# A change to a kernel

A Trainium2 kernel in Tile. Each change is traced through the code before it is run; then its result is given, and at the end why.

## The inputs

The reference program's inputs, by name, type and shape:

~~~text
L0_attn_hidden_states: float32 [8, 512, 128]
L0_attn_Wq: float32 [128, 128]
L0_attn_Wk: float32 [128, 128]
L0_attn_Wv: float32 [128, 128]
L0_attn_Wg: float32 [128, 128]
L0_attn_Wo: float32 [128, 128]
L0_attn_lepe_w: float32 [128, 1, 5]
L0_attn_lepe_b: float32 [128]
L0_ffn_shared_gate: float32 [256, 128]
L0_ffn_shared_up: float32 [256, 128]
L0_ffn_shared_down: float32 [128, 256]
L0_ffn_gate_w: float32 [8, 128, 256]
L0_ffn_up_w: float32 [8, 128, 256]
L0_ffn_down_w: float32 [8, 256, 128]
L0_ffn_router_w: float32 [8, 128]
L0_ffn_routing_bias: float32 [8]
~~~

## The kernel

This version passes the check below. Parts that the changes do not touch are left out, as marked.

~~~python
from contextlib import ExitStack
import concourse.bass as bass
import concourse.tile as tile
from concourse import mybir
from concourse.masks import make_identity
from concourse._compat import with_exitstack
F32 = mybir.dt.float32
AF = mybir.ActivationFunctionType
ALU = mybir.AluOpType
AX = mybir.AxisListType
PSUM = bass.MemoryType.PSUM
P = 128
NB = 8
S = 512
C = S // P
D = 128
H = 8
DK = D // H
KL = 5
PAD = KL // 2
E = 8
I = 256
NI = I // P
EPS = 1e-5
VW = D + H
NG = 2
GB = NB // NG
GC = GB * C
GT = GC * P
# ... lines 30 to 35 stand in the diff
    tc: tile.TileContext,
    x: bass.AP,
    wq: bass.AP,
    wkv: bass.AP,
    wg: bass.AP,
    wo: bass.AP,
    lepe_w: bass.AP,
    lepe_b: bass.AP,
    sh_gate: bass.AP,
    sh_up: bass.AP,
    sh_down: bass.AP,
    gate_w: bass.AP,
    up_w: bass.AP,
    down_w: bass.AP,
    router_w: bass.AP,
    router_b: bass.AP,
    rope_f: bass.AP,
    rope_t: bass.AP,
    head_mask: bass.AP,
    before: bass.AP,
    out: bass.AP,
):
    nc = tc.nc
    I32 = mybir.dt.int32
# ... lines 60 to 73 stand in the diff
    rw_sb = const.tile([P, E], F32, tag="rw", name="rw_sb")
    rb_sb = const.tile([P, E], F32, tag="rb", name="rb_sb")
    sgw = const.tile([P, I], F32, tag="sgw", name="sgw")
    suw = const.tile([P, I], F32, tag="suw", name="suw")
    sdw = const.tile([P, NI, D], F32, tag="sdw", name="sdw")
    load_x(0)
    nc.scalar.dma_start(rw_sb, router_w)
    nc.scalar.dma_start(rb_sb, router_b.partition_broadcast(P))
    nc.scalar.dma_start(sgw, sh_gate)
    nc.scalar.dma_start(suw, sh_up)
    nc.scalar.dma_start(sdw, sh_down.rearrange("(k p) d -> p k d", p=P))
    for b in range(1, NB):
        load_x(b)
    wx = const.tile([P, E, EW], F32, tag="wx", name="wx")
    nc.sync.dma_start(wx[:, :, 0:I], gate_w.rearrange("e p i -> p e i"))
    nc.sync.dma_start(wx[:, :, I : 2 * I], up_w.rearrange("e p i -> p e i"))
    for k in range(NI):
        nc.sync.dma_start(
            wx[:, :, 2 * I + k * D : 2 * I + (k + 1) * D],
            down_w[:, k * P : (k + 1) * P, :].rearrange("e p d -> p e d"),
        )
    wxf = wx.rearrange("p e w -> p (e w)")
    wq_sb = const.tile([P, D], F32, tag="wq", name="wq_sb")
    wqr_sb = const.tile([P, D], F32, tag="wqr", name="wqr_sb")
    wkv_sb = const.tile([P, 2 * D], F32, tag="wkv", name="wkv_sb")
    wg_sb = const.tile([P, D], F32, tag="wg", name="wg_sb")
    wo_sb = const.tile([P, D], F32, tag="wo", name="wo_sb")
    lw_sb = const.tile([P, KL], F32, tag="lw", name="lw_sb")
    lb_sb = const.tile([P, 1], F32, tag="lb", name="lb_sb")
    ropef_sb = const.tile([P, 2, S], F32, tag="ropef", name="ropef_sb")
    ropet_sb = const.tile([P, 2, C, DK], F32, tag="ropet", name="ropet_sb")
    hmask_sb = const.tile([P, VW], F32, tag="hmask", name="hmask_sb")
    before_sb = const.tile([P, E, E], F32, tag="before", name="before_sb")
    for dst, src in (
        (before_sb, before.rearrange("p (e j) -> p e j", e=E)),
        (wkv_sb, wkv), (wq_sb, wq), (wg_sb, wg), (wo_sb, wo), (lw_sb, lepe_w), (lb_sb, lepe_b),
        (ropet_sb, rope_t), (ropef_sb, rope_f), (hmask_sb, head_mask),
    ):
        nc.sync.dma_start(dst, src)
    ident = const.tile([P, P], F32, tag="ident", name="ident")
    make_identity(nc, ident)
    ones = const.tile([P, P], F32, tag="ones", name="ones")
    nc.gpsimd.memset(ones, 1.0)
    neghalf = const.tile([P, C], F32, tag="neghalf", name="neghalf")
    nc.gpsimd.memset(neghalf, -0.5)
    ahead = const.tile([P, P], F32, tag="ahead", name="ahead")
    nc.gpsimd.memset(ahead, -1.0)
    nc.gpsimd.affine_select(
        out=ahead, in_=ahead, pattern=[[-1, P]], base=0, channel_multiplier=1,
        compare_op=ALU.is_ge, fill=0.0,
    )
    F16 = mybir.dt.float16
    def iota(name, shape, pattern, base=0, channel=0, dt=F32):
        t = const.tile(shape, dt, tag=name, name=name)
        nc.gpsimd.iota(
            t, pattern=pattern, base=base, channel_multiplier=channel,
            allow_small_or_imprecise_dtypes=True,
        )
        return t
    place = iota("place", [P, P], [[1, P]], dt=F16)
    tiles = iota("tiles", [P, NT], [[1, NT]], dt=F16)
    starts = iota("starts", [P, NT], [[P, NT]])
    token = iota("token", [P, K2, GC], [[0, K2], [P, GC]], channel=1, dt=F16)
    first = iota("first", [P, E, GC], [[-1, E], [0, GC]], base=E)
# ... lines 138 to 208 stand in the diff
        def t3(name):
            return rt.tile(shape, F32, tag=name, name=f"{name}_{u}")
        def t2(name, n=GC, bufs=1, dt=F32):
            return rt.tile([P, n], dt, tag=name, name=f"{name}_{u}", bufs=bufs)
        def over_e(t):
# ... lines 214 to 638 stand in the diff
    fr = np.arange(S, dtype=np.float32)[:, None] * inv.astype(np.float32)[None, :]
    cos = np.cos(np.concatenate([fr, fr], axis=-1)).astype(np.float32)
    sin = np.sin(np.concatenate([-fr, fr], axis=-1)).astype(np.float32)
    rope_f = np.stack([np.tile(cos.T, (H, 1)), np.tile(sin.T, (H, 1))], axis=1)
    rope_t = np.stack(
        [t.reshape(C, P, DK).transpose(1, 0, 2) for t in (cos, sin)], axis=1
    )
    head = np.arange(D) // DK
    scale = np.float32(DK ** -0.5)
    mask = np.concatenate(
        [head[:, None] == head[None, :], head[:, None] == np.arange(H)[None, :]], axis=1
    ).astype(np.float32) * scale
    lower = (np.arange(E)[None, :] < np.arange(E)[:, None]).astype(np.float32).reshape(1, E * E)
    before = np.tile(lower, (P, 1))
    return {"rope_f": rope_f, "rope_t": rope_t, "head_mask": mask, "before": before}
def kernel(**inputs):
    import numpy as _np
    import concourse.bacc as _bacc
    import concourse.tile as _tile
    from concourse import mybir as _mybir
    from concourse.bass_utils import run_bass_kernel_spmd as _run
    a = {k: _np.asarray(v) for k, v in inputs.items()}
    at, ff = "L0_attn_", "L0_ffn_"
    given = {
        "x": a[at + "hidden_states"],
        "wq": a[at + "Wq"].T,
        "wkv": _np.concatenate([a[at + "Wk"].T, a[at + "Wv"].T], axis=1),
        "wg": a[at + "Wg"].T,
        "wo": a[at + "Wo"].T,
        "lepe_w": a[at + "lepe_w"].reshape(D, KL),
        "lepe_b": a[at + "lepe_b"].reshape(D, 1),
        "sh_gate": a[ff + "shared_gate"].T,
        "sh_up": a[ff + "shared_up"].T,
        "sh_down": a[ff + "shared_down"].T,
        "gate_w": a[ff + "gate_w"],
        "up_w": a[ff + "up_w"],
        "down_w": a[ff + "down_w"],
        "router_w": a[ff + "router_w"].T,
        "router_b": a[ff + "routing_bias"],
        **_shape_constants(),
    }
    nc = _bacc.Bacc("TRN2", target_bir_lowering=False, num_devices=1)
    arrays, args = {}, []
    for name, v in given.items():
        v = _np.ascontiguousarray(v)
        arrays[f"in_{name}_dram"] = v
        args.append(
            nc.dram_tensor(
                f"in_{name}_dram", v.shape, _mybir.dt.from_np(v.dtype), kind="ExternalInput"
            ).ap()
        )
    args.append(
        nc.dram_tensor("out_0_dram", (NB, S, D), _mybir.dt.float32, kind="ExternalOutput").ap()
    )
    with _tile.TileContext(nc) as tc:
# ... lines 694 to 696 left out
~~~

## The check

Each version is built for the chip and then run in the instruction-level simulator with its race detector on. The run must end, and the outputs must be finite and agree with the reference within bounds. A version can fail by a data race, a semaphore race, a deadlock, NaN or inf, wrong values, a read of memory that it has not written, or a refusal by the build. The simulator fills memory that was never written with NaN and refuses most reads of bytes that still belong to an earlier tile. Tile gives a tile its slot at its first write; tiles of one tag take their slots in the order in which the code first writes them, while other ready work may be reordered; a deadlock over slots is found when the kernel is built.

## Change 1, to the kernel above

~~~diff
--- before.py
+++ after.py
@@ -30,6 +30,138 @@
 K2 = 2
 NT = K2 * GC + E - 1
 EW = 2 * I + NI * D
+class Order:
+    def __init__(self):
+        self.t = {"PE": 0.0, "DVE": 0.0, "ACT": 0.0, "POOL": 0.0, "SP": 0.0}
+        self.ready, self.used, self.rings, self.open = {}, {}, {}, set()
+        self.mark = 0.0
+        self.table = None
+    def ring(self, tag, pool, bufs, shape):
+        self.rings[tag] = [pool, bufs, shape, []]
+    def free_at(self, tag):
+        _, bufs, _, names = self.rings[tag]
+        if len(names) < bufs:
+            return 0.0
+        old = names[-bufs]
+        if old in self.open:
+            return None
+        return max(self.used.get(old, 0.0), self.ready.get(old, 0.0))
+    def take(self, tag, name):
+        pool, bufs, shape, names = self.rings[tag]
+        at = self.free_at(tag)
+        assert at is not None, (tag, name)
+        t = pool.tile(shape, F32, tag=tag, name=name)
+        names.append(t.tensor.name)
+        self.open.add(t.tensor.name)
+        self.used[t.tensor.name] = at
+        return t
+    def free(self, *tiles):
+        for t in tiles:
+            self.open.remove(t.tensor.name)
+    def note(self, eng, op, a, k):
+        aps = [v for v in list(a) + list(k.values()) if isinstance(v, bass.AP)]
+        out, ins = aps[0], aps[1:]
+        if k.get("out") is not None:
+            out = k["out"]
+            ins = [v for v in aps if v is not out]
+        for v in k.values():
+            if isinstance(v, bass.IndirectOffsetOnAxis):
+                ins.append(v.ap)
+        n = 1
+        for d in out.shape[1:]:
+            n *= d
+        lag = 0.15
+        if eng == "PE":
+            if op == "transpose":
+                cost = 0.125
+            elif ins[0].dtype != F32:
+                cost = 0.08
+            else:
+                cost = max(0.25, 0.00168 * n)
+        elif op == "dma_start":
+            cost, lag = 0.08, 2.2
+        elif op == "indirect_dma_start":
+            cost, lag = 1.25, 1.6
+        elif eng == "DVE":
+            cost = 0.13 + 0.00105 * n
+            if op == "bn_stats":
+                cost = 0.2
+            elif op == "bn_aggr":
+                cost = 0.08
+            elif op == "scalar_tensor_tensor":
+                cost += 0.08
+            elif op == "tensor_reduce":
+                cost = 0.36 if ins[0].shape[-1] > 1 else 0.25
+        elif eng == "ACT":
+            cost = 0.16 + 0.00083 * n
+            f = a[2] if op == "activation" and len(a) > 2 else None
+            if f in (AF.Silu, AF.Sigmoid) and f != self.table:
+                cost += 1.3
+                self.table = f
+        else:
+            cost = 1.03 if op == "tensor_tensor" else 0.2
+        start = self.t[eng]
+        for v in ins:
+            start = max(start, self.ready.get(v.tensor.name, 0.0))
+        o = out.tensor.name
+        start = max(start, self.used.get(o, 0.0))
+        end = start + cost
+        self.t[eng] = end
+        self.ready[o] = max(self.ready.get(o, 0.0), end + lag)
+        for v in ins:
+            nm = v.tensor.name
+            self.used[nm] = max(self.used.get(nm, 0.0), end + 0.1)
+        self.mark = max(self.mark, end + lag)
+class Eng:
+    def __init__(self, order, engine, name):
+        self.order, self.engine, self.name = order, engine, name
+    def __getattr__(self, op):
+        f = getattr(self.engine, op)
+        def call(*a, **k):
+            r = f(*a, **k)
+            self.order.note(self.name, op, a, k)
+            return r
+        return call
+class Want:
+    def __init__(self, *tags, on=(), gate=None, mark=True, queue=None):
+        self.tags, self.on, self.gate, self.mark, self.queue = tags, on, gate, mark, queue
+class Lane:
+    def __init__(self, rank, gen):
+        self.rank, self.gen, self.want, self.marked = rank, gen, Want(), 0.0
+    def at(self, order):
+        w = self.want
+        if w.gate is not None and not w.gate():
+            return None
+        t = self.marked if w.mark else 0.0
+        for tag in w.tags:
+            f = order.free_at(tag)
+            if f is None:
+                return None
+            t = max(t, f)
+        for v in w.on:
+            t = max(t, order.ready.get(v.tensor.name, 0.0))
+        if w.queue:
+            t = max(t, order.t[w.queue] - 2.0)
+        return t
+    def step(self, order):
+        order.mark = 0.0
+        self.want = next(self.gen, None)
+        self.marked = order.mark
+        return self.want is not None
+def run_lanes(order, lanes):
+    while lanes:
+        now = order.t["PE"]
+        best = None
+        for lane in lanes:
+            t = lane.at(order)
+            if t is None:
+                continue
+            key = (max(t, now), lane.rank)
+            if best is None or key < best[0]:
+                best = (key, lane)
+        assert best is not None
+        if not best[1].step(order):
+            lanes.remove(best[1])
 @with_exitstack
 def kernel_body(
     ctx: ExitStack,
@@ -60,14 +192,20 @@
     ctx.enter_context(tc.manual_schedule())
     const = ctx.enter_context(tc.tile_pool(name="const", bufs=1))
     keep = ctx.enter_context(tc.tile_pool(name="keep", bufs=1))
-    work = ctx.enter_context(tc.tile_pool(name="work", bufs=3))
+    work = ctx.enter_context(tc.tile_pool(name="work", bufs=1))
     rt = ctx.enter_context(tc.tile_pool(name="rt", bufs=1))
-    ex = ctx.enter_context(tc.tile_pool(name="ex", bufs=3))
     dram = ctx.enter_context(tc.tile_pool(name="dram", bufs=1, space=bass.MemoryType.DRAM))
-    ps_gu = ctx.enter_context(tc.tile_pool(name="ps_gu", bufs=2, space=PSUM))
-    ps_tr = ctx.enter_context(tc.tile_pool(name="ps_tr", bufs=2, space=PSUM))
-    ps_y = ctx.enter_context(tc.tile_pool(name="ps_y", bufs=1, space=PSUM))
-    ps_side = ctx.enter_context(tc.tile_pool(name="ps_side", bufs=3, space=PSUM))
+    od = Order()
+    pe, dve, act = Eng(od, nc.tensor, "PE"), Eng(od, nc.vector, "DVE"), Eng(od, nc.scalar, "ACT")
+    pool, sp = Eng(od, nc.gpsimd, "POOL"), Eng(od, nc.sync, "SP")
+    for tag, bufs, shape, space in (
+        ("gu", 2, [P, 2 * I], PSUM), ("tr", 2, [P, 2 * P], PSUM), ("y", 1, [P, D], PSUM),
+        ("side", 3, [P, S], PSUM), ("xg", 8, [P, D], None), ("xT", 3, [P, P], None),
+        ("sg", 3, [P, I], None), ("hh", 3, [P, I], None), ("hT", 3, [P, NI * P], None),
+        ("ys", 3, [P, D], None),
+    ):
+        kw = {"space": space} if space else {}
+        od.ring(tag, ctx.enter_context(tc.tile_pool(name=f"r_{tag}", bufs=bufs, **kw)), bufs, shape)
     xres = [const.tile([P, C, D], F32, tag=f"x{b}", name=f"x{b}") for b in range(NB)]
     def load_x(b):
         nc.sync.dma_start(xres[b], x[b].rearrange("(c p) d -> p c d", p=P))
@@ -138,71 +276,78 @@
     carry = const.tile([P, E, GC], F32, tag="carry", name="carry")
     nc.gpsimd.memset(carry, 1.0)
     nc.gpsimd.memset(carry[:, :, 0:1], 0.0)
-    wq_h = wq_sb.rearrange("p (h t d) -> p h t d", h=H, t=2)
-    wqr_h = wqr_sb.rearrange("p (h t d) -> p h t d", h=H, t=2)
-    for t in range(2):
-        nc.gpsimd.tensor_copy(wqr_h[:, :, t, :], wq_h[:, :, 1 - t, :])
     def side(name):
-        return ps_side.tile([P, S], F32, tag="side", name=name)
-    def norm(b, u, xn, xnT):
+        return od.take("side", name)
+    def swap_q():
+        wq_h = wq_sb.rearrange("p (h t d) -> p h t d", h=H, t=2)
+        wqr_h = wqr_sb.rearrange("p (h t d) -> p h t d", h=H, t=2)
+        for t in range(2):
+            dve.tensor_copy(wqr_h[:, :, t, :], wq_h[:, :, 1 - t, :])
+    def mine(bl, shape, tag, name):
+        return work.tile(shape, F32, tag=f"{tag}{bl}", name=name)
+    def norm(b, bl, u, xn, xnT):
         xb = xres[b]
-        st = work.tile([P, C, 6], F32, tag="st", name=f"st_{u}")
-        mv = work.tile([P, C, 2], F32, tag="mv", name=f"mv_{u}")
-        for c in range(C):
-            nc.vector.bn_stats(st[:, c, :], xb[:, c, :])
-        for c in range(C):
-            nc.vector.bn_aggr(mv[:, c, :], st[:, c, :])
-        ve = work.tile([P, C], F32, tag="ve", name=f"ve_{u}")
-        nc.vector.tensor_scalar_add(ve, mv[:, :, 1], EPS)
-        rstd = work.tile([P, C], F32, tag="rstd", name=f"rstd_{u}")
-        nc.gpsimd.tensor_tensor(rstd, ve, neghalf, ALU.pow)
-        yield
-        shift = work.tile([P, C], F32, tag="shift", name=f"shift_{u}")
-        nc.vector.scalar_tensor_tensor(shift, mv[:, :, 0], -1.0, rstd, ALU.mult, ALU.mult)
-        for c in range(C):
-            nc.scalar.activation(
+        st = mine(bl, [P, C, 6], "st", f"st_{u}")
+        mv = mine(bl, [P, C, 2], "mv", f"mv_{u}")
+        for c in range(C):
+            dve.bn_stats(st[:, c, :], xb[:, c, :])
+        for c in range(C):
+            dve.bn_aggr(mv[:, c, :], st[:, c, :])
+        ve = mine(bl, [P, C], "ve", f"ve_{u}")
+        dve.tensor_scalar_add(ve, mv[:, :, 1], EPS)
+        rstd = mine(bl, [P, C], "rstd", f"rstd_{u}")
+        pool.tensor_tensor(rstd, ve, neghalf, ALU.pow)
+        yield Want()
+        shift = mine(bl, [P, C], "shift", f"shift_{u}")
+        dve.scalar_tensor_tensor(shift, mv[:, :, 0], -1.0, rstd, ALU.mult, ALU.mult)
+        for c in range(C):
+            act.activation(
                 xn[:, c, :], xb[:, c, :], AF.Identity,
                 bias=shift[:, c : c + 1], scale=rstd[:, c : c + 1],
             )
-        yield
+        yield Want("side")
         pt = side(f"pxn_{u}")
         for c in range(C):
-            nc.tensor.transpose(pt[:, c * P : (c + 1) * P], xn[:, c, :], ident)
-        nc.scalar.copy(xnT, pt)
-        yield
+            pe.transpose(pt[:, c * P : (c + 1) * P], xn[:, c, :], ident)
+        act.copy(xnT, pt)
+        od.free(pt)
     class Group:
         def __init__(self, f, g):
             self.u = f"{f}_{g}"
             self.f, self.g = f, g
             u = self.u
             self.xnT = {}
+            self.prepared = 0
             self.routed = False
+            self.begun = self.done = 0
             self.pr = rt.tile([P, E, GC], F32, tag="pr", name=f"pr_{u}", bufs=2)
             self.xn_d = dram.tile([GT, D], F32, tag=f"xnd{u}", name=f"xnd_{u}")
             self.y_d = dram.tile([NT * P, D], F32, tag=f"yd{u}", name=f"yd_{u}")
+            self.shared = set()
     def prep(G, bl):
         b = G.g * GB + bl
         u = f"f{G.u}_{bl}"
         xnT = keep.tile([P, S], F32, tag="xnT", name=f"xnT_{u}", bufs=2 * GB)
+        xn = mine(bl, [P, C, D], "xn", f"xn_{u}")
+        yield from norm(b, bl, u, xn, xnT)
         G.xnT[bl] = xnT
-        xn = work.tile([P, C, D], F32, tag="xn", name=f"xn_{u}")
-        yield from norm(b, u, xn, xnT)
-        nc.sync.dma_start(
+        sp.dma_start(
             G.xn_d[bl * S : (bl + 1) * S, :].rearrange("(c p) d -> p c d", p=P), xn
         )
+        yield Want("side", on=[xnT], mark=False)
         pl = side(f"pl_{u}")
         for c in range(C):
-            nc.tensor.matmul(
+            pe.matmul(
                 pl[:, c * E : (c + 1) * E], xnT[:, c * P : (c + 1) * P], rw_sb,
                 start=True, stop=True,
             )
-        yield
-        nc.vector.tensor_tensor(
+        dve.tensor_tensor(
             G.pr[:, :, bl * C : (bl + 1) * C],
             pl[:, : C * E].rearrange("p (c e) -> p e c", e=E),
             rb_sb.unsqueeze(2).to_broadcast([P, E, C]), ALU.add,
         )
-        yield
+        od.free(pl)
+        G.prepared += 1
     def route(G):
         u = G.u
         shape = [P, E, GC]
@@ -214,425 +359,407 @@
             return t.rearrange("p e c -> p c e")
         def best(scores, name):
             m = t2(f"m{name}")
-            nc.vector.tensor_reduce(m, over_e(scores), AX.X, ALU.max)
+            dve.tensor_reduce(m, over_e(scores), AX.X, ALU.max)
             has = t3(f"has{name}")
-            nc.vector.tensor_tensor(
+            dve.tensor_tensor(
                 has, scores, m.unsqueeze(1).to_broadcast(shape), ALU.is_equal
             )
-            nc.vector.tensor_tensor(has, has, first, ALU.mult)
+            dve.tensor_tensor(has, has, first, ALU.mult)
             low = t2(f"low{name}")
-            nc.vector.tensor_reduce(low, over_e(has), AX.X, ALU.max)
-            nc.vector.tensor_tensor(
+            dve.tensor_reduce(low, over_e(has), AX.X, ALU.max)
+            dve.tensor_tensor(
                 has, has, low.unsqueeze(1).to_broadcast(shape), ALU.is_equal
             )
             return m, has
-        nc.scalar.activation(G.pr, G.pr, AF.Sigmoid)
-        yield
+        yield Want(gate=lambda: G.prepared == GB, on=[G.pr])
+        act.activation(G.pr, G.pr, AF.Sigmoid)
+        yield Want()
         m1, one1 = best(G.pr, "a")
         rest = t3("rest")
-        nc.vector.scalar_tensor_tensor(rest, one1, -2.0, G.pr, ALU.mult, ALU.add)
-        yield
+        dve.scalar_tensor_tensor(rest, one1, -2.0, G.pr, ALU.mult, ALU.add)
+        yield Want()
         m2, one2 = best(rest, "b")
         both = t3("both")
-        nc.vector.tensor_tensor(both, one1, one2, ALU.add)
+        dve.tensor_tensor(both, one1, one2, ALU.add)
+        yield Want("side")
         bothf = both.rearrange("p e c -> p (e c)")
         pc = side(f"pc_{u}")
         EC = E * GC
-        nc.tensor.matmul(pc[:, 0:EC], ahead, bothf, start=True, stop=True)
-        nc.tensor.matmul(pc[:, EC : 2 * EC], ones, bothf, start=True, stop=True)
+        pe.matmul(pc[:, 0:EC], ahead, bothf, start=True, stop=True)
+        pe.matmul(pc[:, EC : 2 * EC], ones, bothf, start=True, stop=True)
         G.w = rt.tile([P, K2, GC], F32, tag="w", name=f"w_{u}", bufs=2)
         den = t2("den")
-        nc.vector.tensor_tensor(den, m1, m2, ALU.add)
-        nc.vector.reciprocal(den, den)
+        dve.tensor_tensor(den, m1, m2, ALU.add)
+        dve.reciprocal(den, den)
         for k, m in enumerate((m1, m2)):
-            nc.vector.scalar_tensor_tensor(G.w[:, k, :], m, 0.5, den, ALU.mult, ALU.mult)
-        yield
+            dve.scalar_tensor_tensor(G.w[:, k, :], m, 0.5, den, ALU.mult, ALU.mult)
+        yield Want()
         upto = t3("upto")
-        nc.vector.tensor_tensor_scan(
+        dve.tensor_tensor_scan(
             upto.rearrange("p e c -> p (e c)"), carry.rearrange("p e c -> p (e c)"),
             pc[:, EC : 2 * EC], 0.0, ALU.mult, ALU.add,
         )
         cnt = t2("cnt", E, dt=I32)
-        nc.vector.tensor_scalar_add(cnt, upto[:, :, GC - 1], float(P - 1))
-        nc.vector.tensor_single_scalar(cnt, cnt, -P, ALU.bitwise_and)
+        dve.tensor_scalar_add(cnt, upto[:, :, GC - 1], float(P - 1))
+        dve.tensor_single_scalar(cnt, cnt, -P, ALU.bitwise_and)
         size = t2("size", E)
-        nc.vector.tensor_copy(size, cnt)
+        dve.tensor_copy(size, cnt)
         base = t2("base", E)
         prod = rt.tile([P, E, E], F32, tag="prod", name=f"prod_{u}")
-        nc.vector.tensor_tensor(
+        dve.tensor_tensor(
             prod, before_sb, size.unsqueeze(1).to_broadcast([P, E, E]), ALU.mult
         )
-        nc.vector.tensor_reduce(base, prod, AX.X, ALU.add)
-        yield
+        dve.tensor_reduce(base, prod, AX.X, ALU.add)
+        yield Want()
         at = t3("at")
-        nc.vector.tensor_tensor(at.rearrange("p e c -> p (e c)"), pc[:, 0:EC],
-                                upto.rearrange("p e c -> p (e c)"), ALU.add)
-        nc.vector.tensor_tensor(
+        dve.tensor_tensor(at.rearrange("p e c -> p (e c)"), pc[:, 0:EC],
+                          upto.rearrange("p e c -> p (e c)"), ALU.add)
+        od.free(pc)
+        dve.tensor_tensor(
             at, at, base.unsqueeze(2).to_broadcast(shape), ALU.add
         )
         slot = rt.tile([P, K2, GC], F32, tag="slot", name=f"slot_{u}")
         for k, one in enumerate((one1, one2)):
-            nc.vector.tensor_tensor(one, one, at, ALU.mult)
-            nc.vector.tensor_reduce(slot[:, k, :], over_e(one), AX.X, ALU.add)
+            dve.tensor_tensor(one, one, at, ALU.mult)
+            dve.tensor_reduce(slot[:, k, :], over_e(one), AX.X, ALU.add)
         G.slot = rt.tile([P, K2, GC], I32, tag="sloti", name=f"sloti_{u}", bufs=2)
-        nc.vector.tensor_copy(G.slot, slot)
-        yield
+        dve.tensor_copy(G.slot, slot)
+        yield Want()
         parts = rt.tile([P, 2, K2, GC], I32, tag="parts", name=f"parts_{u}")
-        nc.vector.tensor_single_scalar(parts[:, 0], G.slot, P - 1, ALU.bitwise_and)
-        nc.vector.tensor_single_scalar(parts[:, 1], G.slot, 7, ALU.arith_shift_right)
+        dve.tensor_single_scalar(parts[:, 0], G.slot, P - 1, ALU.bitwise_and)
+        dve.tensor_single_scalar(parts[:, 1], G.slot, 7, ALU.arith_shift_right)
         partf = rt.tile([P, 2, K2, GC], F16, tag="partf", name=f"partf_{u}")
-        nc.vector.tensor_copy(partf, parts)
+        dve.tensor_copy(partf, parts)
         rows = rt.tile([P, K2, GC, P], F16, tag="rows", name=f"rows_{u}")
         cols = rt.tile([P, K2, GC, NT], F16, tag="cols", name=f"cols_{u}")
-        pi = side(f"pi_{u}")
-        n = 0
-        for k in range(K2):
-            nc.vector.tensor_tensor(
-                cols[:, k], tiles.unsqueeze(1).to_broadcast([P, GC, NT]),
-                partf[:, 1, k].unsqueeze(2).to_broadcast([P, GC, NT]), ALU.is_equal,
-            )
-            nc.vector.tensor_tensor(
-                cols[:, k], cols[:, k], token[:, k].unsqueeze(2).to_broadcast([P, GC, NT]),
-                ALU.mult,
-            )
-            for h in range(2):
-                hs = slice(h * GC // 2, (h + 1) * GC // 2)
-                nc.vector.tensor_tensor(
-                    rows[:, k, hs], place.unsqueeze(1).to_broadcast([P, GC // 2, P]),
-                    partf[:, 0, k, hs].unsqueeze(2).to_broadcast([P, GC // 2, P]), ALU.is_equal,
-                )
-                yield
-                for c in range(h * GC // 2, (h + 1) * GC // 2):
-                    nc.tensor.matmul(
-                        pi[:, :NT], rows[:, k, c, :], cols[:, k, c, :],
-                        start=(n == 0), stop=(n == K2 * GC - 1),
+        QC = GC // 2
+        pi = None
+        for q in range(2 * K2 + 1):
+            if q < 2 * K2:
+                k, hs = q // 2, slice((q % 2) * QC, (q % 2 + 1) * QC)
+                dve.tensor_tensor(
+                    cols[:, k, hs], tiles.unsqueeze(1).to_broadcast([P, QC, NT]),
+                    partf[:, 1, k, hs].unsqueeze(2).to_broadcast([P, QC, NT]), ALU.is_equal,
+                )
+                dve.tensor_tensor(
+                    cols[:, k, hs], cols[:, k, hs],
+                    token[:, k, hs].unsqueeze(2).to_broadcast([P, QC, NT]), ALU.mult,
+                )
+                dve.tensor_tensor(
+                    rows[:, k, hs], place.unsqueeze(1).to_broadcast([P, QC, P]),
+                    partf[:, 0, k, hs].unsqueeze(2).to_broadcast([P, QC, P]), ALU.is_equal,
+                )
+            else:
+                ends = t2("ends", E)
+                dve.tensor_tensor(ends, base, size, ALU.add)
+                te = rt.tile([1, NT, E], F32, tag="te", name=f"te_{u}")
+                dve.tensor_tensor(
+                    te, ends[0:1].unsqueeze(1).to_broadcast([1, NT, E]),
+                    starts[0:1].unsqueeze(2).to_broadcast([1, NT, E]), ALU.is_le,
+                )
+                tn = rt.tile([1, NT], F32, tag="tn", name=f"tn_{u}")
+                dve.tensor_reduce(tn, te, AX.X, ALU.add)
+                G.te = rt.tile([1, NT], I32, tag="tei", name=f"tei_{u}", bufs=2)
+                dve.tensor_scalar(G.te, tn, float(E - 1), float(EW), ALU.min, ALU.mult)
+            if q:
+                p = q - 1
+                for c in range((p % 2) * QC, (p % 2 + 1) * QC):
+                    pe.matmul(
+                        pi[:, :NT], rows[:, p // 2, c, :], cols[:, p // 2, c, :],
+                        start=(p == 0 and c == 0), stop=(p == 2 * K2 - 1 and c == GC - 1),
                     )
-                    n += 1
-        ends = t2("ends", E)
-        nc.vector.tensor_tensor(ends, base, size, ALU.add)
-        te = rt.tile([1, NT, E], F32, tag="te", name=f"te_{u}")
-        nc.vector.tensor_tensor(
-            te, ends[0:1].unsqueeze(1).to_broadcast([1, NT, E]),
-            starts[0:1].unsqueeze(2).to_broadcast([1, NT, E]), ALU.is_le,
-        )
-        tn = rt.tile([1, NT], F32, tag="tn", name=f"tn_{u}")
-        nc.vector.tensor_reduce(tn, te, AX.X, ALU.add)
-        G.te = rt.tile([1, NT], I32, tag="tei", name=f"tei_{u}", bufs=2)
-        nc.vector.tensor_scalar(G.te, tn, float(E - 1), float(EW), ALU.min, ALU.mult)
+            if q == 0:
+                yield Want("side", mark=True)
+                pi = side(f"pi_{u}")
+            elif q < 2 * K2:
+                yield Want(mark=True)
         G.idx = rt.tile([P, NT], I32, tag="idx", name=f"idx_{u}", bufs=2)
-        nc.vector.tensor_copy(G.idx, pi[:, :NT])
+        dve.tensor_copy(G.idx, pi[:, :NT])
+        od.free(pi)
         G.routed = True
-        yield
     def act_mul(gu, pg, pu, name):
-        sg = ex.tile([P, I], F32, tag="sg", name=f"sg_{name}")
-        nc.scalar.activation(sg, pg, AF.Silu)
-        nc.vector.tensor_tensor(gu, pu, sg, ALU.mult)
-    def shared(G, bl):
+        sg = od.take("sg", f"sg_{name}")
+        act.activation(sg, pg, AF.Silu)
+        dve.tensor_tensor(gu, pu, sg, ALU.mult)
+        od.free(sg)
+    finished = []
+    def shared(G, bl, turn):
         b = G.g * GB + bl
         u = f"s{G.u}_{bl}"
+        yield Want(gate=lambda: bl in G.xnT and len(finished) >= turn - 1)
         xnT = G.xnT[bl]
-        gu = work.tile([P, NI, S], F32, tag="sgu", name=f"gu_{u}")
+        yield Want("gu", "sg", on=[xnT])
+        gu = keep.tile([P, NI, S], F32, tag="sgu", name=f"gu_{u}", bufs=2)
         for h in range(2):
             toks = slice(h * I, (h + 1) * I)
             for k in range(NI):
+                if h or k:
+                    yield Want("gu", "sg", mark=False)
                 cols = slice(k * P, (k + 1) * P)
-                ps = ps_gu.tile([P, 2 * I], F32, tag="gu", name=f"pgu_{u}_{h}_{k}")
-                nc.tensor.matmul(ps[:, 0:I], sgw[:, cols], xnT[:, toks], start=True, stop=True)
-                nc.tensor.matmul(
+                ps = od.take("gu", f"pgu_{u}_{h}_{k}")
+                pe.matmul(ps[:, 0:I], sgw[:, cols], xnT[:, toks], start=True, stop=True)
+                pe.matmul(
                     ps[:, I : 2 * I], suw[:, cols], xnT[:, toks], start=True, stop=True
                 )
                 act_mul(gu[:, k, toks], ps[:, 0:I], ps[:, I : 2 * I], f"{u}_{h}_{k}")
-                yield
+                od.free(ps)
+        yield Want("side")
         py = side(f"py_{u}")
         for c in range(C):
             cs = slice(c * P, (c + 1) * P)
             for k in range(NI):
-                nc.tensor.matmul(
+                pe.matmul(
                     py[:, cs], gu[:, k, cs], sdw[:, k, :], start=(k == 0), stop=(k == NI - 1)
                 )
-        yield
         xf = xres[b].rearrange("p c d -> p (c d)")
-        nc.vector.scalar_tensor_tensor(xf, py, 0.5, xf, ALU.mult, ALU.add)
-        yield
-    xg, xT, hh, hT, regs = {}, {}, {}, {}, {}
+        dve.scalar_tensor_tensor(xf, py, 0.5, xf, ALU.mult, ALU.add)
+        od.free(py)
+        G.shared.add(bl)
+        finished.append((G, bl))
+    regs = {}
     RB = 13
-    def gather(G, j):
-        t = ex.tile([P, D], F32, tag="xg", name=f"xg_{G.u}_{j}", bufs=8)
-        xg[G, j] = t
-        nc.gpsimd.indirect_dma_start(
-            out=t, out_offset=None, in_=G.xn_d,
+    LEAD = 6
+    def tile_lane(G, j):
+        u = f"{G.u}_{j}"
+        yield Want(
+            "xg", gate=lambda: G.routed and G.begun == j and G.begun - G.done < LEAD,
+            queue="POOL",
+        )
+        yield Want("xg", on=[G.idx, G.xn_d], queue="POOL")
+        G.begun += 1
+        xg = od.take("xg", f"xg_{u}")
+        pool.indirect_dma_start(
+            out=xg, out_offset=None, in_=G.xn_d,
             in_offset=bass.IndirectOffsetOnAxis(ap=G.idx[:, j : j + 1], axis=0),
         )
-    def turn(G, j):
-        ps = ps_tr.tile([P, 2 * P], F32, tag="tr", name=f"px_{G.u}_{j}")
-        nc.tensor.transpose(ps[:, 0:P], xg.pop((G, j)), ident)
-        t = ex.tile([P, P], F32, tag="xT", name=f"xT_{G.u}_{j}")
-        xT[G, j] = t
-        nc.scalar.copy(t, ps[:, 0:P])
-    def gate_up(G, j):
-        if j % RB == 0:
-            n = min(RB, NT - j)
+        yield Want("tr", "xT")
+        ps = od.take("tr", f"px_{u}")
+        pe.transpose(ps[:, 0:P], xg, ident)
+        xT = od.take("xT", f"xT_{u}")
+        act.copy(xT, ps[:, 0:P])
+        od.free(ps, xg)
+        yield Want("gu", "sg", "hh")
+        if (G, j) not in regs:
+            first_j = j - j % RB
+            n = min(RB, NT - first_j)
             _, got = nc.values_load_multi_w_load_instructions(
-                G.te[0:1, j : j + n], engines=[mybir.EngineType.PE], min_val=0,
+                G.te[0:1, first_j : first_j + n], engines=[mybir.EngineType.PE], min_val=0,
                 max_val=(E - 1) * EW,
                 skip_runtime_bounds_check_because="a tile's expert is clamped on the chip",
             )
             for i, r in enumerate(got):
-                regs[G, j + i] = r
-        ps = ps_gu.tile([P, 2 * I], F32, tag="gu", name=f"pgu_{G.u}_{j}")
-        nc.tensor.matmul(
-            ps, xT.pop((G, j)), wxf[:, bass.ds(regs[G, j], 2 * I)], start=True, stop=True
-        )
-        t = ex.tile([P, I], F32, tag="hh", name=f"hh_{G.u}_{j}")
-        hh[G, j] = t
-        act_mul(t, ps[:, 0:I], ps[:, I : 2 * I], f"{G.u}_{j}")
-    def turn_h(G, j):
-        ps = ps_tr.tile([P, 2 * P], F32, tag="tr", name=f"ph_{G.u}_{j}")
-        h = hh.pop((G, j))
+                regs[G, first_j + i] = r
+        ps = od.take("gu", f"pgu_{u}")
+        pe.matmul(ps, xT, wxf[:, bass.ds(regs[G, j], 2 * I)], start=True, stop=True)
+        hh = od.take("hh", f"hh_{u}")
+        act_mul(hh, ps[:, 0:I], ps[:, I : 2 * I], u)
+        od.free(ps, xT)
+        yield Want("tr", "hT")
+        ps = od.take("tr", f"ph_{u}")
         for k in range(NI):
-            nc.tensor.transpose(
-                ps[:, k * P : (k + 1) * P], h[:, k * P : (k + 1) * P], ident
-            )
-        t = ex.tile([P, NI * P], F32, tag="hT", name=f"hT_{G.u}_{j}")
-        hT[G, j] = t
-        nc.scalar.copy(t, ps)
-    def down(G, j):
-        ps = ps_y.tile([P, D], F32, tag="y", name=f"py_{G.u}_{j}")
-        h = hT.pop((G, j))
+            pe.transpose(
+                ps[:, k * P : (k + 1) * P], hh[:, k * P : (k + 1) * P], ident
+            )
+        hT = od.take("hT", f"hT_{u}")
+        act.copy(hT, ps)
+        od.free(ps, hh)
+        yield Want("y", "ys")
+        ps = od.take("y", f"py_{u}")
         for k in range(NI):
-            nc.tensor.matmul(
-                ps, h[:, k * P : (k + 1) * P],
+            pe.matmul(
+                ps, hT[:, k * P : (k + 1) * P],
                 wxf[:, bass.ds(regs[G, j] + (2 * I + k * D), D)],
                 start=(k == 0), stop=(k == NI - 1),
             )
-        y = ex.tile([P, D], F32, tag="y", name=f"y_{G.u}_{j}")
-        nc.scalar.copy(y, ps)
-        nc.sync.dma_start(G.y_d[j * P : (j + 1) * P, :], y)
+        y = od.take("ys", f"y_{u}")
+        act.copy(y, ps)
+        sp.dma_start(G.y_d[j * P : (j + 1) * P, :], y)
+        od.free(ps, hT, y)
+        G.done += 1
     def combine(G, bl):
         b = G.g * GB + bl
         u = f"{G.u}_{bl}"
-        yy = work.tile([P, C, K2, D], F32, tag="yy", name=f"yy_{u}")
-        for c in range(C):
+        yield Want(gate=lambda: G.done == NT)
+        yy = mine(bl, [P, C, K2, D], "yy", f"yy_{u}")
+        for c in range(C):
+            yield Want(on=[G.y_d], queue="POOL", mark=False)
             for k in range(K2):
                 col = bl * C + c
-                nc.gpsimd.indirect_dma_start(
+                pool.indirect_dma_start(
                     out=yy[:, c, k, :], out_offset=None, in_=G.y_d,
                     in_offset=bass.IndirectOffsetOnAxis(ap=G.slot[:, k, col : col + 1], axis=0),
                 )
-            yield
-        yield
-        yield
+        yield Want(on=[yy], gate=lambda: bl in G.shared)
         for c in range(C):
             for k in range(K2):
                 col = bl * C + c
-                nc.vector.scalar_tensor_tensor(
+                dve.scalar_tensor_tensor(
                     xres[b][:, c, :], yy[:, c, k, :], G.w[:, k, col : col + 1],
                     xres[b][:, c, :], ALU.mult, ALU.add,
                 )
-            if c % 2:
-                yield
-    def store(b):
-        nc.sync.dma_start(out[b].rearrange("(c p) d -> p c d", p=P), xres[b])
-    def attention(b):
+    def attention(b, bl):
         u = f"a{b}"
-        xnT = work.tile([P, S], F32, tag="axnT", name=f"axnT_{b}")
-        xn = work.tile([P, C, D], F32, tag="xn", name=f"xn_{u}")
-        yield from norm(b, u, xn, xnT)
-        kt = work.tile([P, C, D], F32, tag="kt", name=f"kt_{b}")
-        kx = work.tile([P, C, D], F32, tag="kx", name=f"kx_{b}")
-        vt = work.tile([P, C, VW], F32, tag="vt", name=f"vt_{b}")
-        nc.vector.memset(vt[:, :, D:VW], 1.0)
+        lies = {"o": "kx", "gT": "kt", "y": "qx"}
+        def own(shape, tag):
+            return mine(bl, shape, lies.get(tag, tag), f"{tag}_{b}")
+        xnT = own([P, S], "axnT")
+        xn = mine(bl, [P, C, D], "xn", f"xn_{u}")
+        yield from norm(b, bl, u, xn, xnT)
+        kt = own([P, C, D], "kt")
+        kx = own([P, C, D], "kx")
+        vt = own([P, C, VW], "vt")
+        dve.memset(vt[:, :, D:VW], 1.0)
         for g in range(C // 2):
+            yield Want("side", on=[xnT], mark=False)
             cs = slice(2 * g, 2 * g + 2)
-            pkv = side(f"pkv_{b}_{g}").rearrange("p (c n) -> p c n", c=2)
+            ps = side(f"pkv_{b}_{g}")
+            pkv = ps.rearrange("p (c n) -> p c n", c=2)
             for j in range(2):
                 c = 2 * g + j
-                nc.tensor.matmul(
+                pe.matmul(
                     pkv[:, j, :], xnT[:, c * P : (c + 1) * P], wkv_sb, start=True, stop=True
                 )
-            yield
-            nc.scalar.copy(vt[:, cs, 0:D], pkv[:, :, D : 2 * D])
+            act.copy(vt[:, cs, 0:D], pkv[:, :, D : 2 * D])
             k4 = pkv[:, :, 0:D].rearrange("p c (h d) -> p c h d", h=H)
             cos = ropet_sb[:, 0, cs, :].unsqueeze(2).to_broadcast([P, 2, H, DK])
             sin = ropet_sb[:, 1, cs, :].unsqueeze(2).to_broadcast([P, 2, H, DK])
             kt4 = kt[:, cs, :].rearrange("p c (h d) -> p c h d", h=H)
             kx4 = kx[:, cs, :].rearrange("p c (h d) -> p c h d", h=H)
-            nc.vector.tensor_tensor(kt4, k4, cos, ALU.mult)
+            dve.tensor_tensor(kt4, k4, cos, ALU.mult)
             lo, hi = slice(0, DK // 2), slice(DK // 2, DK)
-            nc.vector.tensor_tensor(kx4[..., lo], k4[..., hi], sin[..., lo], ALU.mult)
-            nc.vector.tensor_tensor(kx4[..., hi], k4[..., lo], sin[..., hi], ALU.mult)
+            dve.tensor_tensor(kx4[..., lo], k4[..., hi], sin[..., lo], ALU.mult)
+            dve.tensor_tensor(kx4[..., hi], k4[..., lo], sin[..., hi], ALU.mult)
+            od.free(ps)
+        dve.tensor_tensor(kt, kt, kx, ALU.add)
+        qT = own([P, S], "qT")
+        qx = own([P, S], "qx")
+        yield Want("side", mark=False)
         pq = side(f"pq_{b}")
-        nc.tensor.matmul(pq, wq_sb, xnT, start=True, stop=True)
-        yield
-        nc.vector.tensor_tensor(kt, kt, kx, ALU.add)
-        qT = work.tile([P, S], F32, tag="qT", name=f"qT_{b}")
-        qx = work.tile([P, S], F32, tag="qx", name=f"qx_{b}")
-        nc.vector.tensor_tensor(qT, pq, ropef_sb[:, 0, :], ALU.mult)
+        pe.matmul(pq, wq_sb, xnT, start=True, stop=True)
+        dve.tensor_tensor(qT, pq, ropef_sb[:, 0, :], ALU.mult)
+        od.free(pq)
+        yield Want("side", mark=False)
         pqr = side(f"pqr_{b}")
-        nc.tensor.matmul(pqr, wqr_sb, xnT, start=True, stop=True)
-        yield
-        nc.vector.tensor_tensor(qx, pqr, ropef_sb[:, 1, :], ALU.mult)
+        pe.matmul(pqr, wqr_sb, xnT, start=True, stop=True)
+        dve.tensor_tensor(qx, pqr, ropef_sb[:, 1, :], ALU.mult)
+        od.free(pqr)
+        dve.tensor_tensor(qT, qT, qx, ALU.add)
+        yield Want("side", on=[kt, vt], mark=False)
+        pkk = side(f"pkk_{b}")
+        for c in range(C):
+            pe.matmul(
+                pkk[:, :VW], kt[:, c, :], vt[:, c, :], start=(c == 0), stop=(c == C - 1)
+            )
+        kv = own([P, VW], "kv")
+        dve.tensor_tensor(kv, pkk[:, :VW], hmask_sb, ALU.mult)
+        od.free(pkk)
+        yield Want("side", mark=False)
+        pvs = side(f"pvs_{b}")
+        for c in range(C):
+            pe.matmul(
+                pvs[:, :VW], ones, vt[:, c, :], start=(c == 0), stop=(c == C - 1)
+            )
+        vs = own([P, VW], "vs")
+        act.copy(vs, pvs[:, :VW])
+        od.free(pvs)
+        yield Want("side", mark=False)
         pv = side(f"pva_{b}")
-        nc.tensor.matmul(pv, wkv_sb[:, D : 2 * D], xnT, start=True, stop=True)
-        yield
-        nc.vector.tensor_tensor(qT, qT, qx, ALU.add)
-        vp = work.tile([P, S + 2 * PAD], F32, tag="vp", name=f"vp_{b}")
-        nc.vector.memset(vp[:, 0:PAD], 0.0)
-        nc.vector.memset(vp[:, PAD + S :], 0.0)
-        nc.scalar.copy(vp[:, PAD : PAD + S], pv)
-        pkk = side(f"pkk_{b}")
-        for c in range(C):
-            nc.tensor.matmul(
-                pkk[:, :VW], kt[:, c, :], vt[:, c, :], start=(c == 0), stop=(c == C - 1)
-            )
-        yield
-        kv = work.tile([P, VW], F32, tag="kv", name=f"kv_{b}")
-        nc.vector.tensor_tensor(kv, pkk[:, :VW], hmask_sb, ALU.mult)
-        pvs = side(f"pvs_{b}")
-        for c in range(C):
-            nc.tensor.matmul(
-                pvs[:, :VW], ones, vt[:, c, :], start=(c == 0), stop=(c == C - 1)
-            )
-        y = work.tile([P, S], F32, tag="y", name=f"y_{b}")
-        nc.vector.tensor_scalar(y, vp[:, 0:S], lw_sb[:, 0:1], lb_sb, ALU.mult, ALU.add)
-        yield
-        vs = work.tile([P, VW], F32, tag="vs", name=f"vs_{b}")
-        nc.scalar.copy(vs, pvs[:, :VW])
-        nd = work.tile([P, C, VW], F32, tag="nd", name=f"nd_{b}")
+        pe.matmul(pv, wkv_sb[:, D : 2 * D], xnT, start=True, stop=True)
+        vp = own([P, S + 2 * PAD], "vp")
+        dve.memset(vp[:, 0:PAD], 0.0)
+        dve.memset(vp[:, PAD + S :], 0.0)
+        act.copy(vp[:, PAD : PAD + S], pv)
+        od.free(pv)
+        nd = own([P, C, VW], "nd")
         for g in range(C // 2):
-            pn = side(f"pn_{b}_{g}")[:, : 2 * VW].rearrange("p (c n) -> p c n", c=2)
+            yield Want("side", on=[qT, kv, vs], mark=False)
+            ps = side(f"pn_{b}_{g}")
+            pn = ps[:, : 2 * VW].rearrange("p (c n) -> p c n", c=2)
             for j in range(2):
                 c = 2 * g + j
-                nc.tensor.matmul(
+                pe.matmul(
                     pn[:, j, :], qT[:, c * P : (c + 1) * P], kv, start=True, stop=True
                 )
-            t = 1 + g
-            nc.vector.scalar_tensor_tensor(
-                y, vp[:, t : t + S], lw_sb[:, t : t + 1], y, ALU.mult, ALU.add
-            )
-            yield
-            nc.vector.tensor_tensor(
+            dve.tensor_tensor(
                 nd[:, 2 * g : 2 * g + 2, :], pn, vs.unsqueeze(1).to_broadcast([P, 2, VW]), ALU.add
             )
-        rd = work.tile([P, C, H], F32, tag="rd", name=f"rd_{b}")
-        nc.vector.reciprocal(rd, nd[:, :, D:VW])
-        o = work.tile([P, C, D], F32, tag="o", name=f"o_{b}")
-        nc.vector.tensor_tensor(
+            od.free(ps)
+        rd = own([P, C, H], "rd")
+        dve.reciprocal(rd, nd[:, :, D:VW])
+        o = own([P, C, D], "o")
+        dve.tensor_tensor(
             o.rearrange("p c (h d) -> p c h d", h=H),
             nd[:, :, 0:D].rearrange("p c (h d) -> p c h d", h=H),
             rd.unsqueeze(3).to_broadcast([P, C, H, DK]),
             ALU.mult,
         )
+        yield Want("side", mark=False)
         pg = side(f"pga_{b}")
-        nc.tensor.matmul(pg, wg_sb, xnT, start=True, stop=True)
-        yield
-        gT = work.tile([P, S], F32, tag="gT", name=f"gT_{b}")
-        nc.scalar.copy(gT, pg)
-        for t in range(3, KL):
-            nc.vector.scalar_tensor_tensor(
+        pe.matmul(pg, wg_sb, xnT, start=True, stop=True)
+        gT = own([P, S], "gT")
+        act.copy(gT, pg)
+        od.free(pg)
+        yield Want(on=[vp], mark=False)
+        y = own([P, S], "y")
+        dve.tensor_scalar(y, vp[:, 0:S], lw_sb[:, 0:1], lb_sb, ALU.mult, ALU.add)
+        for t in range(1, KL):
+            dve.scalar_tensor_tensor(
                 y, vp[:, t : t + S], lw_sb[:, t : t + 1], y, ALU.mult, ALU.add
             )
+        yield Want("side", on=[o], mark=False)
         po = side(f"po_{b}")
         for c in range(C):
-            nc.tensor.transpose(po[:, c * P : (c + 1) * P], o[:, c, :], ident)
-        yield
-        nc.vector.tensor_tensor(y, po, y, ALU.add)
-        nc.vector.tensor_tensor(y, y, gT, ALU.mult)
-        yield
+            pe.transpose(po[:, c * P : (c + 1) * P], o[:, c, :], ident)
+        dve.tensor_tensor(y, po, y, ALU.add)
+        od.free(po)
+        dve.tensor_tensor(y, y, gT, ALU.mult)
+        yield Want("side", on=[y])
         pf = side(f"pf_{b}")
         for c in range(C):
-            nc.tensor.matmul(
+            pe.matmul(
                 pf[:, c * P : (c + 1) * P], y[:, c * P : (c + 1) * P], wo_sb,
                 start=True, stop=True,
             )
-        yield
         xf = xres[b].rearrange("p c d -> p (c d)")
-        nc.vector.tensor_tensor(xf, pf, xf, ALU.add)
-        yield
+        dve.tensor_tensor(xf, pf, xf, ALU.add)
+        od.free(pf)
+        yield Want()
     groups = {(f, g): Group(f, g) for f in range(2) for g in range(NG)}
-    def in_turn(*gens):
-        for g in gens:
-            yield from g
-    def together(*gens):
-        live = list(gens)
-        while live:
-            for g in list(live):
-                if next(g, live) is live:
-                    live.remove(g)
-            yield
-    def run(gen):
-        for _ in gen:
-            pass
-    def preps(G):
-        return in_turn(*[prep(G, bl) for bl in range(GB)])
-    def shares(G):
-        return in_turn(*[shared(G, bl) for bl in range(GB)])
-    def middle(g):
-        G1, G2 = groups[0, g], groups[1, g]
-        def lane(bls):
-            for bl in bls:
-                yield from combine(G1, bl)
-                yield from attention(g * GB + bl)
-                yield from prep(G2, bl)
-        yield from together(lane(range(0, GB, 2)), lane(range(1, GB, 2)))
-        yield from route(G2)
-    def finish(G):
-        def rest(bl):
-            yield from together(combine(G, bl), shared(G, bl))
-            store(G.g * GB + bl)
-        return in_turn(*[rest(bl) for bl in range(GB)])
-    order = [groups[0, 0], groups[0, 1], groups[1, 0], groups[1, 1]]
-    seq = [(G, j) for G in order for j in range(NT)]
-    beside = {
-        order[0]: in_turn(preps(order[1]), route(order[1]), shares(order[1])),
-        order[1]: middle(0),
-        order[2]: middle(1),
-        order[3]: finish(groups[1, 0]),
-    }
-    STEPS = {order[0]: 1, order[1]: 1, order[2]: 1, order[3]: 1}
-    run(preps(order[0]))
-    run(together(route(order[0]), shares(order[0])))
-    lead = 5
-    T = len(seq)
-    def begin(n):
-        if n >= T:
-            return
-        G, j = seq[n]
-        if j == 0 and n:
-            run_until_routed(G)
-        gather(G, j)
-    def run_until_routed(G):
-        side_gen = beside[order[order.index(G) - 1]]
-        while not G.routed:
-            next(side_gen)
-    for n in range(lead):
-        begin(n)
-    turn(*seq[0])
-    turn(*seq[1])
-    gate_up(*seq[0])
-    for n in range(T + 1):
-        G = seq[min(n, T - 1)][0]
-        j = seq[min(n, T - 1)][1]
-        if j == 0 and n and n < T:
-            run(beside[order[order.index(G) - 1]])
-        gen = beside[G]
-        def slot():
-            for _ in range(STEPS[G]):
-                next(gen, None)
-        begin(n + lead)
-        if n + 2 < T:
-            turn(*seq[n + 2])
-        if n + 1 < T:
-            gate_up(*seq[n + 1])
-        if n:
-            down(*seq[n - 1])
-        slot()
-        if n < T:
-            turn_h(*seq[n])
-        slot()
-        slot()
-    run(beside[order[3]])
-    run(finish(groups[1, 1]))
+    stage = [0] * GB
+    def in_stage(n, bl, gen):
+        yield Want(gate=lambda: stage[bl] == n)
+        yield from gen
+        stage[bl] += 1
+    def first_prep(g, bl):
+        yield Want(on=[xres[g * GB + bl]])
+        yield from prep(groups[0, g], bl)
+    def middle(g, bl):
+        yield from combine(groups[0, g], bl)
+        yield Want()
+        yield from attention(g * GB + bl, bl)
+        yield from prep(groups[1, g], bl)
+    def out_lane(g, bl):
+        b = g * GB + bl
+        yield from combine(groups[1, g], bl)
+        sp.dma_start(out[b].rearrange("(c p) d -> p c d", p=P), xres[b])
+    def q_lane():
+        yield Want(gate=lambda: groups[0, 0].routed)
+        swap_q()
+    lanes = [Lane(0, q_lane())]
+    for g in range(NG):
+        for f in range(2):
+            G = groups[f, g]
+            lanes.append(Lane(5 + g, route(G)))
+            for j in range(NT):
+                lanes.append(Lane(40 + 2 * (2 * f + g) + j / NT, tile_lane(G, j)))
+        for bl in range(GB):
+            lanes.append(Lane(10 + 4 * g + bl, in_stage(g, bl, first_prep(g, bl))))
+            lanes.append(Lane(20 + 4 * g + bl, in_stage(NG + g, bl, middle(g, bl))))
+            lanes.append(Lane(60 + 4 * g + bl, in_stage(2 * NG + g, bl, out_lane(g, bl))))
+            for f in range(2):
+                lanes.append(Lane(80 + 8 * f + 4 * g + bl, shared(groups[f, g], bl, (f * NG + g) * GB + bl)))
+    run_lanes(od, lanes)
+    assert not od.open
 def _shape_constants():
     import numpy as np
     inv = (1.0 / np.float32(10000.0) ** (np.arange(0, DK, 2, dtype=np.float32) / np.float32(DK)))
~~~

### Trace

1. Hunks in order.
- New `Order`/`Eng`/`Want`/`Lane`/`run_lanes`: a Python time model that chooses emission order. Its rings are gu 2, tr 2, y 1, side 3 (PSUM), xg 8, xT, sg, hh, hT and ys 3 each.
- Pools: `work` drops to bufs=1 with tags per `bl`, and `ex` goes. `rt` stays bufs=1.
- `swap_q` moves to DVE. `norm`, `prep`, `route`, `shared`, `combine` and `attention` become lanes. sgu moves to `keep`, bufs=2.
- `lies` puts o on kx, gT on kt and y on qx.
- `route` cuts rows/cols into quarters, and `ends` now comes in the last trip.
- The fixed drive loop becomes `run_lanes`, with gates and ranks.

2. PSUM: 2+2+1+3 = 8 tiles of at most 2 KiB, so 8 banks. This fits.

3. SBUF bytes per partition, rounded to 32.
- const: x 16384, wx 24576, the rest 14848, giving 55808.
- keep: 8·2048 + 2·4096 = 24576.
- work per bl: small norm tiles 224, xn 2048, yy 4096, axnT/kt/kx 6144, vt 2176, qT/qx 4096, kv+vs 1088, vp 2080, nd 2176, rd 128. That is 24256, times 4 = 97024.
- rt: pr 1024, six t3 3072, t2 448, w 256, prod 256, slot 128, sloti 256, parts 256, partf 128, rows 8192, cols 2496, te 1248, tn 160, tei 320, idx 320, giving 18560.
- rings: 4096+1536+3072+3072+3072+1536 = 16384.
The total is 212352. The Trainium skill's SBUF page gives 224 − 16, about 208 KiB, or about 212,800. It fits with about 450 bytes left.

4. Aliases. Does o overwrite a live kx? kx is last read by `dve.tensor_tensor(kt, kt, kx, ALU.add)`, before o. kt is last read by the pkk matmuls, before gT. qx is last read by `qT, qT, qx`, before y. These close. Lanes of one bl follow `stage[bl] == n`, so the tags per bl never interleave.

5. PSUM rings. `take` asserts that the old tile is freed, and `free_at` returns None while it is open. Each `take` follows a Want for its tag with no other step between, so these rings cannot be overtaken. The pi group spans yields but holds its own bank, with `start` only at p=0, c=0. This closes.

6. `wqr_sb` is written by `swap_q` when (0,0) is routed. Attention needs `G.done == NT`, which follows routing, so the write comes first.

7. The `rt` tags have no ring. Scratch tags such as size and base have bufs=1 and are shared by all four routes. `route` has only the gate `G.prepared == GB`; nothing asks that the previous route be over. Can route (0,1) be emitted inside route (0,0)? `size` and `base` are written in its scan step, while the last reader is `dve.tensor_tensor(ends, base, size, ALU.add)` in trip q=4, five emissions later. The order must be worked out from the model's costs.

8. First preps. Norm 1 costs 1.25 of DVE each, leaving out the model's 0.15 lag between its dependent DVE ops (DVE at 5.0 on that count), and the Pool marks are then 2.6 to 6.3. On that count the xn marks are 6.6 to 9.8, and the xnT tiles are ready at 10.4 to 12.1. The pl matmuls cost 1.0 each, beside one shared gu step. The fourth ends on PE at about 15.7, with pr ready at about 16.15. The stage 1 preps (ranks 14 to 17) step at 15.7, ahead of route (0,0), and push DVE to 21.0.

9. Route (0,0): sigmoid at 16.5, first `best` at 18.8 (DVE to 23.9), second at 24.0 (DVE to 31.4 behind shared work), and pc taken at about 32.2. Then pl for bl 0 to 2 of group 1 are placed around it. The fourth finds `names[-3]` equal to the open pc, so it waits for the `od.free(pc)` step, emitted at about 36.4. Group 1 is therefore prepared only at about 38, with pr ready near 38.7. The early rt tags (ma, hasa, both, upto) of (0,0) are past their last reads by then.

10. From there both routes are eligible. A shared py step (8·0.25 = 2.0) carries PE to about 39.9. Approximate keys:
- (0,0) q0 at 39.9: DVE 0.5 for parts, then 0.46+0.46+1.2, mark about 41.8.
- (0,1) sigmoid at 39.9, mark about 41.7.
- (0,1) first `best` at 41.7, mark about 43.7.
- (0,0) q1 at 41.8, mark about 45.9.
- (0,1) second `best` at 43.7, mark about 47.6.
- (0,0) q2 at 45.9, mark about 49.8.
- (0,1) pc step at 47.6, DVE 0.75, mark about 50.5.
- (0,0) q3 at 49.8, mark about 52.7.
- (0,1) scan step at 50.5, writing cnt, size and base.
- (0,0) q4 at 52.7, reading base and size.
The second route's write is emitted before the first route's last read.

11. Does the side ring stop this? pi of (0,0) is taken at q1 and stays open until after q4. The third `side` take after it would be blocked. The py of shared bl 1 falls at 39.9, before pi. The next two need eight gu steps, whose two banks are released only as DVE gets through its queue, so both are unlikely before 47.6. The pc of (0,1) is then the first or second take after pi and is allowed. Does rank stop it? Rank 5 wins only if PE time has passed both keys. The q3 mark includes the end of its own matmuls plus the 0.15 lag, so right after q3 PE is still just below the q4 key, unless another PE step falls just there. Neither is a guard, only timing.

12. What follows: with `manual_schedule` the emitted order is kept per engine. `size_f0_1` needs the only slot of tag size, and that slot frees after all accessors of `size_f0_0`. One accessor is the `ends` add, later on the same DVE queue. DVE would wait for its own later instruction, a slot cycle found at build.

13. Remaining places. xnT has 8 slots. Its ninth write is in `prep` of f=1, and the `combine` before it in the same lane is gated on `bl in G.shared`, so the shared lane of that bl is over by then. sgu bufs=2 is held by `len(finished) >= turn - 1`, which lets at most two of these lanes be open, also when they finish out of order. G.w and G.slot with bufs=2 are reused by f=1 only after the combine of (0,0) and its attentions. The y_d and xn_d reads have their writers emitted earlier, through `G.done == NT` and `G.routed`.

14. Weighing: space, banks and aliases hold. The unguarded bufs=1 `rt` tags meet two overlapping routes. The hand order puts the second route's size/base write before the first route's `ends` by about two model microseconds. The estimates are coarse, so a pass is possible if the order tips the other way. The forecast is a deadlock over the slots of size and base.

Verdict before the run: it deadlocks (chance of passing: 42 in 100).

### Result

The version deadlocked.

~~~text
DeadlockException: Deadlock detected!
Tile size_0_1_689 (needed by I-690, InstTensorCopy from kernel.py::121) is waiting for a slot of tag 'size' of pool 'rt' (bufs=1); all of that tag's slots are held by size_0_0_542.
If the tiles on a line above must be live at the same time, raise bufs= for their tag or give some of them another tag.
  line 820, in kernel: with _tile.TileContext(nc) as tc:
~~~

## Trying a fix

Steps 7 to 12 found this: `size_0_1_689`, first written by I-690, needs the one slot of tag `size`, held by `size_0_0_542` until the later-emitted `ends` add. A repair must keep whole routes apart, since every scratch tag shares the slip and about 450 bytes cannot double them.

~~~diff
--- before.py
+++ after.py
@@ -349,4 +349,5 @@
         od.free(pl)
         G.prepared += 1
+    routing = []
     def route(G):
         u = G.u
@@ -372,5 +373,6 @@
             )
             return m, has
-        yield Want(gate=lambda: G.prepared == GB, on=[G.pr])
+        yield Want(gate=lambda: G.prepared == GB and not routing, on=[G.pr])
+        routing.append(G)
         act.activation(G.pr, G.pr, AF.Sigmoid)
         yield Want()
@@ -478,4 +480,5 @@
         od.free(pi)
         G.routed = True
+        routing.remove(G)
     def act_mul(gu, pg, pu, name):
         sg = od.take("sg", f"sg_{name}")
~~~

The gate is tested just before the step that appends to `routing`, and the entry stays until the last scratch reads are emitted, so no route can overtake another. The holder has no further gate and can always go on. No tile is added, so space stays at 212352 bytes. Left over are faults the build had not reached, chiefly PE registers: batches of 13 in `regs` from two overlapping groups can be live together. That weighs less than the closed fault. Chance of passing: 79 in 100.

The patched version passed the check.

The run confirms that no slot cycle over the `rt` scratch remains and that the register doubt does not fail this check; it was not run on a chip. The patch cures the fault: `routing` keeps each route's scratch apart from first write to last read. It gives up all overlap of two routes, the harmless early steps included, but leaves other lanes free to interleave. The sentence "A repair must keep whole routes apart" was therefore too strict. Only the accesses to each one-slot tag must be kept apart, and by step 9 the early tags of the first route were already past their last reads. No other printed place was shown to need mending.

## Why change 1 failed

With one slot per tag, every access of one route's tile on the same engine's queue as the next route's first write must be emitted before that write; this follows from the kept emission order and the slot given at first write. `free_at` and `take` see only the rings, not `rt`. Before the change, `run(together(route(order[0]), shares(order[0])))` finished the first route before `beside` could start another.

On a chip. The build stops while the instructions are being ordered, so no program exists and nothing reaches a chip.

The trace in hindsight. The forecast was right. Step 7 found the missing gate, and steps 10 to 12 carried it to the `size` slot.

Step 7 is false in "five emissions later": after the scan step come the `at` step, then q0, q1, q2, q3 and q4, so the reader is six emissions later, with five between. Step 12 is false in "`size_f0_1`" and "`size_f0_0`": `G.u` is `f"{f}_{g}"`, which holds f's value but no letter f, and the tiles are `size_0_1` and `size_0_0`.

The times in steps 8 to 11 are estimates. The result settles only their conclusion that the second route's first write of `size` is emitted before the first route's last read of its own `size`; it does not confirm the microseconds. Step 3's 212352 bytes recount correctly.

The `sgu` gate in step 13 stands unchanged in the patched version, which passed.

To carry over. When a fixed emission order becomes lanes chosen by a time model, list each tag whose slots the model does not track. For each, check that a gate, or another order that the code enforces, keeps the lanes together from holding more tiles of it than `bufs` allows, counted in emission order from first write to last access.
